# A change to a kernel

A Trainium2 kernel in Tile for eight cores. Each change is traced through the code before it is run; then its result is given, and at the end why.

## The reference

~~~python
import numpy as np
import jax
import jax.numpy as jnp
def _softmax(x, axis=-1):
    return jax.nn.softmax(x, axis=axis)
def _gelu(x):
    return jax.nn.gelu(x, approximate=True)
def _silu(x):
    return jax.nn.silu(x)
def _sigmoid(x):
    return jax.nn.sigmoid(x)
def _layernorm(x, axis=-1, eps=1e-05):
    m = jnp.mean(x, axis=axis, keepdims=True)
    v = jnp.var(x, axis=axis, keepdims=True)
    return (x - m) / jnp.sqrt(v + eps)
def _scatter_add(tgt, idx, src, axis=0):
    return tgt.at[idx].add(src)
def _segment_sum(src, seg, n):
    return jax.ops.segment_sum(src, seg, n)
kernel_name = 'mk_adj_ffn_d1_adj_r2_12a894'
def setup_float32(seed: int=0):
    np.random.seed(seed)
    _w = jnp.asarray
    def _rec_inputs():
        import jax
        import jax.numpy as jnp
        _gk = jax.random.key(0)
        x = -0.0005207 + 1.001 * jax.random.normal(jax.random.fold_in(_gk, 1), (4096, 128), jnp.float32)
        _a = jax.random.bernoulli(jax.random.fold_in(_gk, 2), 0.00195312, (4096, 4096))
        _af = _a.astype(jnp.float32)
        adj = _af
        return (x, adj)
    x, adj = _rec_inputs()
    def _L0_gnn_setup():
        import jax, jax.numpy as jnp
        import numpy as np
        N, M, D = (4096, 4096, 128)
        GAMMA = 0.1
        NEG = -9000000000000000.0
        XAVIER_GAIN = 1.414
        key = jax.random.key(0)
        k1, k2, k3, k4, k5 = jax.random.split(key, 5)
        input1 = jax.random.normal(k1, (N, D), dtype=jnp.float32)
        input2 = jax.random.normal(k2, (M, D), dtype=jnp.float32)
        adj = (jax.random.uniform(k3, (N, M)) < 0.004).astype(jnp.float32)
        std = XAVIER_GAIN * float(np.sqrt(2.0 / (D + 1)))
        a1 = jax.random.normal(k4, (D, 1), dtype=jnp.float32) * std
        a2 = jax.random.normal(k5, (D, 1), dtype=jnp.float32) * std
        return {'input1': input1, 'input2': input2, 'adj': adj, 'a1': a1, 'a2': a2}
    _L0_gnn_all = _L0_gnn_setup()
    _L0_gnn_in = {k: v for k, v in _L0_gnn_all.items() if k in ('input2', 'a1', 'a2')}
    del _L0_gnn_all
    def _L0_ffn_setup():
        import jax, jax.numpy as jnp
        import numpy as np
        IN_CH = 128
        OUT_CH = 128
        key = jax.random.key(0)
        kx, kw, kb = jax.random.split(key, 3)
        x = jax.random.normal(kx, (8, 2048, IN_CH), dtype=jnp.float32)
        bound = 1.0 / np.sqrt(IN_CH)
        weight = jax.random.uniform(kw, (OUT_CH, IN_CH), dtype=jnp.float32, minval=-bound, maxval=bound)
        bias = jax.random.uniform(kb, (OUT_CH,), dtype=jnp.float32, minval=-bound, maxval=bound)
        return {'x': x, 'weight': weight, 'bias': bias}
    _L0_ffn_all = _L0_ffn_setup()
    _L0_ffn_in = {k: v for k, v in _L0_ffn_all.items() if k in ('weight', 'bias')}
    del _L0_ffn_all
    return {'x': x, 'adj': adj, 'L0_gnn_input2': _L0_gnn_in['input2'], 'L0_gnn_a1': _L0_gnn_in['a1'], 'L0_gnn_a2': _L0_gnn_in['a2'], 'L0_ffn_weight': _L0_ffn_in['weight'], 'L0_ffn_bias': _L0_ffn_in['bias']}
def reference_float32(x, adj, L0_gnn_input2, L0_gnn_a1, L0_gnn_a2, L0_ffn_weight, L0_ffn_bias):
    import jax
    import jax.numpy as jnp
    def _L0_gnn_ref(input1, input2, adj, a1, a2):
        import jax, jax.numpy as jnp
        import numpy as np
        N, M, D = (4096, 4096, 128)
        GAMMA = 0.1
        NEG = -9000000000000000.0
        XAVIER_GAIN = 1.414
        e = input1 @ a1 + (input2 @ a2).T
        e = jnp.where(e > 0, e, 0.2 * e)
        att = jnp.where(adj > 0, e, NEG)
        att = jax.nn.softmax(att, axis=1)
        deg = jnp.sum(adj, axis=1, keepdims=True)
        att = att * deg
        att = GAMMA * att + (1.0 - GAMMA) * adj
        return att @ input2
    def _L0_ffn_ref(x, weight, bias):
        import jax, jax.numpy as jnp
        import numpy as np
        IN_CH = 128
        OUT_CH = 128
        return jnp.einsum('bsi,oi->bso', x, weight) + bias
    x = x + _L0_gnn_ref(_layernorm(x, axis=-1), L0_gnn_input2, adj, L0_gnn_a1, L0_gnn_a2)
    x = x + _L0_ffn_ref(_layernorm(x, axis=-1)[None], L0_ffn_weight, L0_ffn_bias)[0]
    return x
_drawn_inputs = setup_float32
def setup_float32(seed=0):
    import zlib
    import numpy as np
    out = dict(_drawn_inputs(seed))
    spreads = {}
    factors = {'L0_ffn_bias': 3.466}
    for name, (base, spread) in spreads.items():
        noise = np.random.default_rng([zlib.crc32(name.encode()), seed]).standard_normal(out[name].shape)
        drawn = base * np.exp(spread * noise) if base else spread * noise
        out[name] = jnp.asarray(drawn.astype(out[name].dtype))
    for name, factor in factors.items():
        out[name] = (out[name] * factor).astype(out[name].dtype)
    return out
def setup_inputs():
    return {k: jnp.asarray(v).astype(jnp.bfloat16) for k, v in setup_float32(0).items()}
def reference(**inputs):
    out = reference_float32(**{k: v.astype(jnp.float32) for k, v in inputs.items()})
    return jax.tree.map(lambda v: v.astype(jnp.bfloat16), out)
~~~

## The kernel

This version passes the check below.

~~~python
import math
import concourse.bass as bass
import concourse.tile as tile
from concourse import mybir
from concourse.masks import make_identity
BF = mybir.dt.bfloat16
F32 = mybir.dt.float32
I32 = mybir.dt.int32
ALU = mybir.AluOpType
ACT = mybir.ActivationFunctionType
AX = mybir.AxisListType
ET = mybir.EngineType
PSUM = bass.MemoryType.PSUM
N_IT = 4
N_JT = 32
LOG_SCALE = 72.0 * math.log(2.0)
LN_EPS = 1e-5
T_LIMIT = 20.0
RHO_LIMIT = 2.0 ** 25
NEG_BIG = -3.0e38
DEN_TINY = 2.0 ** -110
SETS = (range(0, 7), range(7, 12), range(12, 16), range(16, 21), range(21, 26), range(26, 32))
D1, P, D2, A, D3, E = SETS
N_EA, N_EP = 2, 1
CUT = 16
def input_shard_spec():
    return {
        "x": (("core_a", "core_b", "hbm"), None),
        "adj": (("core_a", "core_b", "hbm"), None),
    }
def kernel(tc, ins, outs):
    nc = tc.nc
    x, adj, vin = ins["x"], ins["adj"], ins["L0_gnn_input2"]
    a1, a2, wf, bias = ins["L0_gnn_a1"], ins["L0_gnn_a2"], ins["L0_ffn_weight"], ins["L0_ffn_bias"]
    out = outs[0]
    with (
        tc.tile_pool(name="const", bufs=1) as cp,
        tc.tile_pool(name="big", bufs=1) as bp,
        tc.tile_pool(name="work", bufs=2) as wp,
        tc.tile_pool(name="dram", bufs=1, space=bass.MemoryType.DRAM) as dp,
        tc.tile_pool(name="tp", bufs=2, space=PSUM) as tpp,
        tc.tile_pool(name="acc", bufs=1, space=PSUM) as accp,
        tc.tile_pool(name="misc", bufs=1, space=PSUM) as mp,
        tc.manual_schedule(engines={ET.PE, ET.DVE, ET.Activation, ET.SP, ET.Pool}),
    ):
        nc.scalar.preload_act_table_set("natural_log_exp_and_others")
        xs = cp.tile([128, N_IT, 128], BF, name="xs")
        nc.sync.dma_start(out=xs[:], in_=x[:, :].rearrange("(t p) d -> p t d", p=128))
        a1s = cp.tile([128, 1], BF, name="a1s")
        a2s = cp.tile([128, 1], BF, name="a2s")
        nc.scalar.dma_start(out=a1s[:], in_=a1[:, :])
        nc.scalar.dma_start(out=a2s[:], in_=a2[:, :])
        ws = cp.tile([128, 128], BF, name="ws")
        nc.scalar.dma_start(out=ws[:], in_=wf[:, :])
        bs = cp.tile([1, 128], BF, name="bs")
        nc.scalar.dma_start(out=bs[:], in_=bias[:].rearrange("(a d) -> a d", a=1))
        vT = [bp.tile([128, 1, 2048], BF, name=f"vT{h}") for h in range(2)]
        for h in range(2):
            nc.sync.dma_start_transpose(out=vT[h][:], in_=vin[h * 2048:(h + 1) * 2048, :])
        PIECES = {it: ((0, CUT), (CUT, N_JT)) for it in range(N_IT)}
        aTt = {}
        for it in range(N_IT):
            for lo, hi in PIECES[it]:
                aTt[it, lo] = bp.tile([128, hi - lo, 128], BF, name=f"aT{it}_{lo}")
                nc.sync.dma_start_transpose(out=aTt[it, lo][:], in_=adj[it * 128:(it + 1) * 128, lo * 128:hi * 128])
        def aT(it, lo, hi):
            for a, b in PIECES[it]:
                if a <= lo and hi <= b:
                    return aTt[it, a][:, lo - a:hi - a, :]
        warm = cp.tile([128, 128], BF, name="warm")
        nc.vector.memset(warm[:], -1.0)
        ones = cp.tile([128, 512], BF, name="ones")
        nc.vector.memset(ones[:], 1.0)
        nls = cp.tile([128, 1], F32, name="nls")
        nc.vector.memset(nls[:], -LOG_SCALE)
        epsc = cp.tile([128, 1], F32, name="epsc")
        nc.vector.memset(epsc[:], LN_EPS)
        tiny = cp.tile([128, 1], F32, name="tiny")
        nc.vector.memset(tiny[:], 1e-30)
        tinyd = cp.tile([128, 1], F32, name="tinyd")
        nc.vector.memset(tinyd[:], DEN_TINY * 2.0 ** 40)
        ident = cp.tile([128, 128], BF, name="ident")
        make_identity(nc, ident[:])
        identf = cp.tile([128, 128], F32, name="identf")
        make_identity(nc, identf[:])
        va = []
        for g in range(4):
            vg = bp.tile([128, 8, 130], BF, name=f"va{g}")
            nc.gpsimd.memset(vg[:, :, 128:130], 1.0)
            va.append(vg)
        wm = accp.tile([128, 512], F32, name="wm", tag="acc2")
        def spin(n):
            for _ in range(n):
                nc.tensor.matmul(wm[:, 0:128], lhsT=warm[:], rhs=warm[:], start=True, stop=True)
        spin(21)
        ea = cp.tile([128, N_JT], F32, name="ea")
        eb = cp.tile([128, N_JT], F32, name="eb")
        t_all = cp.tile([128, N_JT], F32, name="t_all")
        t2 = cp.tile([128, N_JT], F32, name="t2")
        tps = mp.tile([128, N_JT], F32, name="tps", tag="m")
        tvs, accs = {}, {}
        def v_cols(jt):
            return vT[jt // 16][:, 0, (jt % 16) * 128:(jt % 16) * 128 + 128]
        def v_dot(g):
            for jt in range(g * 8, g * 8 + 8):
                nc.tensor.matmul(tps[:, jt:jt + 1], lhsT=v_cols(jt), rhs=a2s[:],
                                 start=(jt == 0), stop=(jt % 8 == 7), skip_group_check=True)
        def v_back(g, bs=range(8)):
            if g not in tvs:
                tvs[g] = tpp.tile([128, 1024], BF, name="tv", tag="tp")
            for b in bs:
                nc.tensor.transpose(tvs[g][:, b * 128:(b + 1) * 128], v_cols(g * 8 + b), ident[:])
        def v_aug(g, eng=None):
            src = tvs[g][:].rearrange("p (b d) -> p b d", b=8)
            if eng is None:
                nc.scalar.activation(va[g][:, :, 0:128], src, ACT.Copy)
            else:
                eng.tensor_copy(out=va[g][:, :, 0:128], in_=src)
        def v_exp(lo, hi):
            hs = slice(lo, hi)
            nc.scalar.activation(ea[:, hs], tps[:, hs], ACT.Exp, bias=nls[:])
            nc.scalar.activation(eb[:, hs], tps[:, hs], ACT.Exp, bias=nls[:], scale=0.2)
        def product(it, jts, lhs, reg, first, last):
            if it not in accs:
                accs[it] = accp.tile([128, 512], F32, name=f"acc{it}", tag=f"acc{it}")
            for jt in jts:
                nc.tensor.matmul(accs[it][:, reg * 256:reg * 256 + 129], lhsT=lhs(jt),
                                 rhs=va[jt // 8][:, jt % 8, 0:129],
                                 start=(first and jt == 0), stop=(last and jt == N_JT - 1), skip_group_check=True)
        LO, HI = range(0, CUT), range(CUT, N_JT)
        def agg(it, jts=range(N_JT)):
            product(it, jts, lambda jt: aT(it, jt, jt + 1)[:, 0, :], 0, True, True)
        st = cp.tile([128, N_IT, 6], F32, name="st")
        mv = cp.tile([128, N_IT, 2], F32, name="mv")
        rs = cp.tile([128, N_IT], F32, name="rs")
        sc = cp.tile([128, 2, N_IT], F32, name="sc")
        sb = cp.tile([128, 2, N_IT], BF, name="sb")
        xT = cp.tile([128, 512], BF, name="xT")
        rho = cp.tile([128, 512], BF, name="rho")
        chk = cp.tile([128, 2], F32, name="chk")
        xmb = cp.tile([128, N_IT, 128], F32, name="xmb")
        x0 = cp.tile([128, N_IT, 128], F32, name="x0")
        us = [bp.tile([128, len(r), 512], BF, name=f"u{r[0]}") for r in SETS]
        def u(jt):
            for r, t in zip(SETS, us):
                if jt in r:
                    return t[:, jt - r[0], :]
        def upper(eng, jts):
            for jt in jts:
                eng.tensor_scalar(out=u(jt), in0=rho[:], scalar1=ea[:, jt:jt + 1], scalar2=eb[:, jt:jt + 1],
                                  op0=ALU.mult, op1=ALU.max)
        def upper_act(jts):
            lrs = [wp.tile([128, 512], F32, name="lr", bufs=4) for _ in jts]
            for jt, lr in zip(jts, lrs):
                nc.scalar.activation(lr[:], sp[:], ACT.Relu, bias=t_all[:, jt:jt + 1])
            for jt, lr in zip(jts, lrs):
                nc.scalar.activation(u(jt), lr[:], ACT.Exp, scale=0.8, bias=t2[:, jt:jt + 1])
        misc = accp.tile([128, 512], F32, name="misc", tag="acc3")
        bb = cp.tile([128, 128], F32, name="bb")
        wT = cp.tile([128, 128], BF, name="wT")
        tx = tpp.tile([128, 1024], BF, name="tx", tag="tp")
        for t in range(N_IT):
            nc.tensor.transpose(tx[:, t * 128:(t + 1) * 128], xs[:, t, :], ident[:])
        nc.tensor.matmul(misc[:, 260:261], lhsT=warm[:], rhs=a1s[:], start=True, stop=True)
        for t in range(N_IT):
            nc.vector.bn_stats(out=st[:, t, :], in_=xs[:, t, :])
        for t in range(N_IT):
            nc.vector.bn_aggr(out=mv[:, t, :], in_=st[:, t, :])
        nc.scalar.activation(xT[:], tx[:, 0:512], ACT.Copy)
        nc.scalar.activation(rs[:], mv[:, :, 1], ACT.Ln, bias=epsc[:])
        nc.scalar.activation(rs[:], rs[:], ACT.Exp, scale=-0.5)
        spin(7)
        for t in range(N_IT):
            nc.tensor.matmul(misc[:, 256 + t:257 + t], lhsT=xT[:, t * 128:(t + 1) * 128], rhs=a1s[:], start=True, stop=True)
        spin(6)
        wst = cp.tile([128, 1], F32, name="wst")
        wc = cp.tile([128, 128], BF, name="wc")
        nc.scalar.activation(wc[:], ws[:], ACT.Copy, scale=1.0 / 128.0, accum_out=wst[:])
        nc.gpsimd.tensor_scalar(out=wc[:], in0=ws[:], scalar1=wst[:], scalar2=None, op0=ALU.subtract)
        nc.vector.scalar_tensor_tensor(out=sc[:, 0, :], in0=mv[:, :, 0], scalar=misc[:, 260:261], in1=misc[:, 256:260],
                                       op0=ALU.mult, op1=ALU.add)
        nc.vector.tensor_tensor(out=sc[:, 1, :], in0=sc[:, 0, :], in1=rs[:], op=ALU.mult)
        nc.vector.tensor_tensor(out=sb[:, 0, :], in0=sc[:, 0, :], in1=rs[:], op=ALU.mult)
        nc.vector.tensor_tensor(out=sb[:, 1, :], in0=sc[:, 1, :], in1=sb[:, 0, :], op=ALU.subtract)
        def center(eng, its):
            for it in its:
                eng.tensor_scalar(out=x0[:, it, :], in0=xs[:, it, :], scalar1=mv[:, it, 0:1], scalar2=None,
                                  op0=ALU.subtract)
        def mean_bias(its):
            for it in its:
                nc.gpsimd.tensor_scalar(out=xmb[:, it, :], in0=bb[:], scalar1=mv[:, it, 0:1], scalar2=None,
                                        op0=ALU.add)
        v_dot(0)
        v_back(0)
        v_exp(0, 8)
        sp = mp.tile([128, 512], F32, name="sp", tag="sp")
        for h in range(2):
            for t in range(N_IT):
                nc.tensor.matmul(sp[:, t * 128:(t + 1) * 128], lhsT=sb[:, h, t:t + 1].broadcast_to([128, 128]),
                                 rhs=ident[:], start=(h == 0 and t == 0), stop=(h == 1), skip_group_check=True)
        v_dot(1)
        nc.tensor.matmul(misc[:, 128:256], lhsT=ones[0:1, 0:128], rhs=bs[:], start=True, stop=True)
        v_aug(0, nc.vector)
        center(nc.vector, range(0, 2))
        v_back(1)
        nc.scalar.activation(rho[:], sp[:], ACT.Exp, scale=0.8, accum_out=chk[:, 0:1])
        v_aug(1)
        v_dot(2)
        v_dot(3)
        v_back(2)
        okc = cp.tile([128, 2], BF, name="okc")
        flag = cp.tile([1, 1], I32, name="flag")
        upper(nc.vector, range(0, 2))
        nc.vector.tensor_reduce(out=chk[:, 1:2], in_=tps[:], axis=AX.X, op=ALU.max, apply_absolute_value=True)
        upper(nc.vector, range(2, 3))
        nc.vector.tensor_scalar(out=okc[:, 0:1], in0=chk[:, 1:2], scalar1=T_LIMIT, scalar2=None, op0=ALU.is_le)
        nc.vector.scalar_tensor_tensor(out=okc[:, 1:2], in0=chk[:, 0:1], scalar=RHO_LIMIT, in1=okc[:, 0:1],
                                       op0=ALU.is_le, op1=ALU.mult)
        v_exp(8, 32)
        nc.scalar.activation(t_all[:], tps[:], ACT.Copy)
        v_back(3)
        nc.tensor.matmul(misc[0:1, 0:1], lhsT=okc[:, 1:2], rhs=ones[:, 0:1], start=True, stop=True)
        upper(nc.gpsimd, P)
        upper(nc.gpsimd, E[N_EA:N_EA + N_EP])
        upper(nc.vector, range(3, 4))
        nc.vector.tensor_scalar(out=flag[:], in0=misc[0:1, 0:1], scalar1=127.5, scalar2=None, op0=ALU.is_lt)
        upper(nc.vector, D1[4:])
        nc.vector.tensor_scalar(out=t2[:], in0=t_all[:], scalar1=0.2, scalar2=-LOG_SCALE, op0=ALU.mult, op1=ALU.add)
        agg(0, LO)
        tw = tpp.tile([128, 1024], BF, name="tw", tag="tp")
        nc.tensor.transpose(tw[:, 0:128], wc[:], ident[:])
        v_aug(2)
        nc.scalar.activation(bb[:], misc[:, 128:256], ACT.Copy)
        v_aug(3)
        mean_bias(range(0, 2))
        upper_act(A[:2])
        upper_act(A[2:])
        nc.scalar.activation(wT[:], tw[:, 0:128], ACT.Copy)
        upper_act(E[:N_EA])
        unsafe = nc.values_load(flag[0:1, 0:1], engines=[ET.DVE, ET.SP, ET.Activation], min_val=0, max_val=1)
        with tc.If(unsafe > 0):
            t_dram = dp.tile([4096], F32, name="t_dram")
            m_dram = dp.tile([512], F32, name="m_dram")
            with tc.tile_pool(name="slow", bufs=1) as fp:
                nc.sync.dma_start(out=t_dram[:].rearrange("(c p) -> p c", p=128), in_=t_all[:])
                s_bc = fp.tile([128, 512], F32, name="s_bc")
                nc.scalar.activation(s_bc[:], sp[:], ACT.Copy)
                t_bc = fp.tile([128, 1024], F32, name="t_bc")
                rows = fp.tile([128, 1024], BF, name="rows")
                pen = fp.tile([128, 1024], F32, name="pen")
                mt = fp.tile([128, N_IT, 4], F32, name="mt")
                for g in range(4):
                    gs = slice(g * 1024, (g + 1) * 1024)
                    nc.sync.dma_start(out=t_bc[:], in_=t_dram[gs].rearrange("(a n) -> a n", a=1).broadcast_to([128, 1024]))
                    for it in range(N_IT):
                        nc.sync.dma_start(out=rows[:], in_=adj[it * 128:(it + 1) * 128, gs])
                        nc.vector.tensor_scalar(out=pen[:], in0=rows[:], scalar1=0.0, scalar2=NEG_BIG,
                                                op0=ALU.is_le, op1=ALU.mult)
                        nc.vector.tensor_tensor(out=pen[:], in0=pen[:], in1=t_bc[:], op=ALU.add)
                        nc.vector.tensor_reduce(out=mt[:, it, g:g + 1], in_=pen[:], axis=AX.X, op=ALU.max)
                mt2 = fp.tile([128, N_IT], F32, name="mt2")
                nc.vector.tensor_reduce(out=mt2[:], in_=mt[:], axis=AX.X, op=ALU.max)
                nc.sync.dma_start(out=m_dram[:].rearrange("(t p) -> p t", p=128), in_=mt2[:])
                m = fp.tile([128, 512], F32, name="m")
                nc.sync.dma_start(out=m[:], in_=m_dram[:].rearrange("(a n) -> a n", a=1).broadcast_to([128, 512]))
                nc.vector.tensor_tensor(out=m[:], in0=m[:], in1=s_bc[:], op=ALU.add)
                nc.vector.scalar_tensor_tensor(out=m[:], in0=m[:], scalar=0.2, in1=m[:], op0=ALU.mult, op1=ALU.max)
                for jt in range(N_JT):
                    z = fp.tile([128, 512], F32, name="z")
                    nc.vector.tensor_scalar(out=z[:], in0=s_bc[:], scalar1=t_all[:, jt:jt + 1], scalar2=None, op0=ALU.add)
                    nc.vector.scalar_tensor_tensor(out=z[:], in0=z[:], scalar=0.2, in1=z[:], op0=ALU.mult, op1=ALU.max)
                    nc.vector.tensor_tensor(out=z[:], in0=z[:], in1=m[:], op=ALU.subtract)
                    nc.vector.tensor_scalar(out=z[:], in0=z[:], scalar1=0.0, scalar2=-200.0, op0=ALU.min, op1=ALU.max)
                    nc.scalar.activation(z[:], z[:], ACT.Exp, bias=nls[:])
                    nc.vector.tensor_copy(out=u(jt), in_=z[:])
        ys, qs = {}, {}
        def epi_y(it):
            qs[it] = wp.tile([128, 2], F32, name="q", bufs=4)
            ys[it] = wp.tile([128, 128], F32, name="y", bufs=4)
            if it == N_IT - 1:
                nc.vector.scalar_tensor_tensor(out=ys[it][:], in0=accs[it][:, 0:128], scalar=0.9, in1=x0[:, it, :],
                                               op0=ALU.mult, op1=ALU.add)
            else:
                nc.scalar.activation(ys[it][:], accs[it][:, 0:128], ACT.Copy, scale=0.9)
            last = it == N_IT - 1
            if not last:
                epi_q(it)
        def epi_q(it):
            last = it == N_IT - 1
            nc.scalar.activation(qs[it][:, 0:1], accs[it][:, 128:129], ACT.Ln, scale=0.1 * (1.0 if last else 2.0 ** 40),
                                 bias=tiny[:])
            if last:
                nc.scalar.activation(qs[it][:, 0:1], qs[it][:, 0:1], ACT.Exp, scale=-1.0)
        def epi_yx(it):
            nc.gpsimd.tensor_tensor(out=ys[it][:], in0=ys[it][:], in1=x0[:, it, :], op=ALU.add)
        mine = bp.tile([128, N_IT, 128], BF, name="mine")
        every = bp.tile([128, N_IT, 1024], BF, name="every")
        w = [bp.tile([128, N_JT, 128], BF, name=f"w{it}") for it in range(N_IT)]
        def weights(it, lo, hi):
            for r, t in zip(SETS, us):
                if lo in r:
                    nc.vector.tensor_tensor(out=w[it][:, lo:hi, :], in0=aT(it, lo, hi),
                                            in1=t[:, lo - r[0]:hi - r[0], it * 128:(it + 1) * 128], op=ALU.min)
        def att(it, jts):
            product(it, jts, lambda jt: w[it][:, jt, :], 1, False, True)
        zs, rss, svs, zTs = {}, {}, {}, {}
        incs = []
        def epi_c(it):
            q, den = qs[it], accs[it][:, 384:385]
            if it < N_IT - 1:
                nc.scalar.activation(q[:, 1:2], den, ACT.Ln, bias=tinyd[:], scale=2.0 ** 40)
                nc.scalar.activation(q[:, 1:2], q[:, 1:2], ACT.Exp, scale=-1.0, bias=q[:, 0:1])
            else:
                nc.vector.tensor_scalar(out=q[:, 1:2], in0=den, scalar1=DEN_TINY, scalar2=q[:, 0:1],
                                        op0=ALU.max, op1=ALU.mult)
                nc.vector.reciprocal(out=q[:, 1:2], in_=q[:, 1:2])
        def epi_z(it):
            z = zs[it] = wp.tile([128, 128], F32, name="z", bufs=4)
            if it < 2:
                cn = wp.tile([128, 128], F32, name="cn")
                nc.scalar.activation(cn[:], accs[it][:, 256:384], ACT.Copy, scale=qs[it][:, 1:2])
                nc.gpsimd.tensor_tensor(out=z[:], in0=cn[:], in1=ys[it][:], op=ALU.add)
            else:
                nc.vector.scalar_tensor_tensor(out=z[:], in0=accs[it][:, 256:384], scalar=qs[it][:, 1:2],
                                               in1=ys[it][:], op0=ALU.mult, op1=ALU.add)
        def epi_x(it):
            nc.gpsimd.tensor_tensor(out=xmb[:, it, :], in0=zs[it][:], in1=xmb[:, it, :], op=ALU.add)
        def epi_bn(it):
            svs[it] = wp.tile([128, 8], F32, name="sv", bufs=4)
            nc.vector.bn_stats(out=svs[it][:, 0:6], in_=zs[it][:])
        def epi_ag(it):
            nc.vector.bn_aggr(out=svs[it][:, 6:8], in_=svs[it][:, 0:6])
        def epi_t(it):
            t = tpp.tile([128, 512], F32, name="zT", tag="tp")
            nc.tensor.transpose(t[:, 0:128], zs[it][:], identf[:])
            zTs[it] = wp.tile([128, 128], BF, name="zTs", bufs=4)
            if it < N_IT - 1:
                nc.scalar.activation(zTs[it][:], t[:, 0:128], ACT.Copy)
            else:
                nc.vector.tensor_copy(out=zTs[it][:], in_=t[:, 0:128])
        def epi_r(it):
            r = rss[it] = wp.tile([128, 1], F32, name="rr", bufs=4)
            nc.scalar.activation(r[:], svs[it][:, 7:8], ACT.Ln, bias=epsc[:])
            nc.scalar.activation(r[:], r[:], ACT.Exp, scale=-0.5)
        def epi_f(it):
            nc.tensor.matmul(accs[it][:, 0:128], lhsT=zTs[it][:], rhs=wT[:], start=True, stop=True)
        def wts(it, r):
            weights(it, r[0], r[-1] + 1)
        def step(it, r):
            wts(it, r)
            att(it, r)
        def upper_safe(r):
            with tc.If(unsafe == 0):
                upper(nc.vector, r)
        step(0, D1[:3])
        step(0, D1[3:])
        agg(0, HI)
        upper_safe(D2)
        step(0, D2)
        upper_safe(D3)
        agg(1, LO)
        step(1, D1)
        step(1, D2)
        step(0, D3)
        agg(1, HI)
        step(1, D3)
        step(0, A)
        step(1, A)
        agg(2, LO)
        step(0, P)
        step(1, P)
        epi_y(0)
        epi_yx(0)
        epi_y(1)
        epi_yx(1)
        center(nc.gpsimd, range(2, N_IT))
        upper_safe(E[N_EA + N_EP:])
        agg(2, HI)
        epi_y(2)
        epi_yx(2)
        step(0, E)
        epi_c(0)
        epi_z(0)
        epi_x(0)
        step(1, E)
        epi_c(1)
        epi_z(1)
        epi_x(1)
        step(2, D1)
        step(2, P)
        step(2, D2)
        step(2, A)
        agg(3, LO)
        step(2, D3)
        wts(2, E)
        wts(3, D1)
        wts(3, P)
        epi_bn(0)
        epi_ag(0)
        epi_bn(1)
        epi_ag(1)
        epi_r(0)
        epi_r(1)
        agg(3, HI)
        epi_t(0)
        epi_t(1)
        att(2, E)
        epi_f(0)
        epi_f(1)
        with tc.collective(replica_groups=[list(range(8))], shared_outs=[every[:]], sems=N_IT) as cc:
            def epi_o(it):
                if it == 2:
                    fr = wp.tile([128, 128], F32, name="fr")
                    nc.scalar.activation(fr[:], accs[it][:, 0:128], ACT.Copy, scale=rss[it][:])
                    nc.gpsimd.tensor_tensor(out=mine[:, it, :], in0=fr[:], in1=xmb[:, it, :], op=ALU.add)
                else:
                    nc.vector.scalar_tensor_tensor(out=mine[:, it, :], in0=accs[it][:, 0:128], scalar=rss[it][:],
                                                   in1=xmb[:, it, :], op0=ALU.mult, op1=ALU.add)
                incs.append(cc.remote_dma_broadcast_einops(every[:, it], mine[:, it], remote_sem=cc.sems[it],
                                                           repeat="R (a b) f -> S (R a) (b f)", sizes={"a": 16, "b": 8}))
            wts(3, D2)
            epi_y(3)
            wts(3, A)
            epi_o(0)
            epi_o(1)
            mean_bias(range(2, N_IT))
            epi_q(3)
            epi_c(2)
            att(3, D1)
            att(3, P)
            att(3, D2)
            att(3, A)
            step(3, D3)
            wts(3, E)
            epi_z(2)
            epi_x(2)
            epi_bn(2)
            epi_ag(2)
            epi_t(2)
            epi_r(2)
            att(3, E)
            epi_f(2)
            epi_o(2)
            epi_c(3)
            epi_z(3)
            epi_x(3)
            epi_bn(3)
            epi_ag(3)
            epi_r(3)
            epi_t(3)
            epi_f(3)
            epi_o(3)
            for it in range(N_IT):
                cc.wait_inc(cc.sems[it], incs[it], acquire=[every[:, it]])
                nc.sync.dma_start(out=out[:, :].rearrange("(r t a b) d -> t r a (b d)", r=8, a=16, b=8)[it],
                                  in_=every[:, it])
~~~

## The check

Each version is built for the chip and then run in the instruction-level simulator with its race detector on. The run must end, and the outputs must be finite and agree with the reference within bounds. A version can fail by a data race, a semaphore race, a deadlock, NaN or inf, wrong values, a read of memory that it has not written, or a refusal by the build. The simulator fills memory that was never written with NaN and refuses most reads of bytes that still belong to an earlier tile. Tile gives a tile its slot at its first write; tiles of one tag take their slots in the order in which the code first writes them, while other ready work may be reordered; a deadlock over slots is found when the kernel is built. The race detector takes semaphore waits and drains, with what follows from them, as order. Queue order serves between TensorE's matmuls and transposes, except in the row-tile case below; on another engine it does not order a compute instruction's write after an earlier compute instruction's read, whatever the distance. It also counts as data races, when nothing orders them, two engines on one PSUM bank and 32-partition quadrant, reads included; two matmuls from different row tiles of one tiling mode into one bank and quadrant; and two Pool instructions in which different Q7 cores both read or both write the same 16 partitions, the cores being counted from each operand's start partition. A wait on an engine's compute instruction covers its earlier compute instructions. Most reads of SBUF or PSUM bytes last written under another tensor's name are refused, padding included.

## Change 1, to the kernel above

~~~diff
--- before.py
+++ after.py
@@ -19,9 +19,9 @@
 RHO_LIMIT = 2.0 ** 25
 NEG_BIG = -3.0e38
 DEN_TINY = 2.0 ** -110
-SETS = (range(0, 7), range(7, 12), range(12, 16), range(16, 21), range(21, 26), range(26, 32))
-D1, P, D2, A, D3, E = SETS
-N_EA, N_EP = 2, 1
+SETS = (range(0, 7), range(7, 10), range(10, 14), range(14, 16), range(16, 20), range(20, 24), range(24, 32))
+D1, P1, A1, D2, P2, A2, D3 = SETS
+X_HI, X_LO = 1.109375, 1.0 / 0.9 - 1.109375
 CUT = 16
 def input_shard_spec():
     return {
@@ -59,8 +59,9 @@
             nc.sync.dma_start_transpose(out=vT[h][:], in_=vin[h * 2048:(h + 1) * 2048, :])
         PIECES = {it: ((0, CUT), (CUT, N_JT)) for it in range(N_IT)}
         aTt = {}
-        for it in range(N_IT):
-            for lo, hi in PIECES[it]:
+        for h in range(2):
+            for it in range(N_IT):
+                lo, hi = PIECES[it][h]
                 aTt[it, lo] = bp.tile([128, hi - lo, 128], BF, name=f"aT{it}_{lo}")
                 nc.sync.dma_start_transpose(out=aTt[it, lo][:], in_=adj[it * 128:(it + 1) * 128, lo * 128:hi * 128])
         def aT(it, lo, hi):
@@ -75,14 +76,19 @@
         nc.vector.memset(nls[:], -LOG_SCALE)
         epsc = cp.tile([128, 1], F32, name="epsc")
         nc.vector.memset(epsc[:], LN_EPS)
-        tiny = cp.tile([128, 1], F32, name="tiny")
-        nc.vector.memset(tiny[:], 1e-30)
+        epsz = cp.tile([128, 1], F32, name="epsz")
+        nc.vector.memset(epsz[:], LN_EPS / 0.81)
+        rb = cp.tile([128, 1], F32, name="rb")
+        nc.vector.memset(rb[:], 40.0 * math.log(2.0) - math.log(9.0))
         tinyd = cp.tile([128, 1], F32, name="tinyd")
         nc.vector.memset(tinyd[:], DEN_TINY * 2.0 ** 40)
         ident = cp.tile([128, 128], BF, name="ident")
         make_identity(nc, ident[:])
         identf = cp.tile([128, 128], F32, name="identf")
         make_identity(nc, identf[:])
+        idx = cp.tile([128, 2, 128], BF, name="idx")
+        nc.vector.tensor_scalar(out=idx[:, 0, :], in0=ident[:], scalar1=X_HI, scalar2=None, op0=ALU.mult)
+        nc.vector.tensor_scalar(out=idx[:, 1, :], in0=ident[:], scalar1=X_LO, scalar2=None, op0=ALU.mult)
         va = []
         for g in range(4):
             vg = bp.tile([128, 8, 130], BF, name=f"va{g}")
@@ -97,7 +103,7 @@
         eb = cp.tile([128, N_JT], F32, name="eb")
         t_all = cp.tile([128, N_JT], F32, name="t_all")
         t2 = cp.tile([128, N_JT], F32, name="t2")
-        tps = mp.tile([128, N_JT], F32, name="tps", tag="m")
+        tps = mp.tile([128, 512], F32, name="tps", tag="m")
         tvs, accs = {}, {}
         def v_cols(jt):
             return vT[jt // 16][:, 0, (jt % 16) * 128:(jt % 16) * 128 + 128]
@@ -120,16 +126,25 @@
             hs = slice(lo, hi)
             nc.scalar.activation(ea[:, hs], tps[:, hs], ACT.Exp, bias=nls[:])
             nc.scalar.activation(eb[:, hs], tps[:, hs], ACT.Exp, bias=nls[:], scale=0.2)
-        def product(it, jts, lhs, reg, first, last):
-            if it not in accs:
-                accs[it] = accp.tile([128, 512], F32, name=f"acc{it}", tag=f"acc{it}")
+        aggs, atts = {}, {}
+        def product(it, jts, lhs, dst, first, last):
             for jt in jts:
-                nc.tensor.matmul(accs[it][:, reg * 256:reg * 256 + 129], lhsT=lhs(jt),
-                                 rhs=va[jt // 8][:, jt % 8, 0:129],
+                nc.tensor.matmul(dst, lhsT=lhs(jt), rhs=va[jt // 8][:, jt % 8, 0:129],
                                  start=(first and jt == 0), stop=(last and jt == N_JT - 1), skip_group_check=True)
         LO, HI = range(0, CUT), range(CUT, N_JT)
-        def agg(it, jts=range(N_JT)):
-            product(it, jts, lambda jt: aT(it, jt, jt + 1)[:, 0, :], 0, True, True)
+        def agg(it, jts):
+            if it not in aggs:
+                t = accp.tile([128, 512], F32, name=f"acc{it}", tag=f"acc{it}")
+                aggs[it] = t[:, 0:129]
+                if it < N_IT - 1:
+                    atts[it] = t[:, 256:385]
+                else:
+                    atts[it] = mp.tile([128, 512], F32, name="att", tag="m")[:, 0:129]
+            product(it, jts, lambda jt: aT(it, jt, jt + 1)[:, 0, :], aggs[it], True, True)
+            if jts[0] == 0:
+                for h in range(2):
+                    nc.tensor.matmul(aggs[it][:, 0:128], lhsT=idx[:, h, :], rhs=xs[:, it, :], start=False, stop=False,
+                                     skip_group_check=True)
         st = cp.tile([128, N_IT, 6], F32, name="st")
         mv = cp.tile([128, N_IT, 2], F32, name="mv")
         rs = cp.tile([128, N_IT], F32, name="rs")
@@ -139,7 +154,6 @@
         rho = cp.tile([128, 512], BF, name="rho")
         chk = cp.tile([128, 2], F32, name="chk")
         xmb = cp.tile([128, N_IT, 128], F32, name="xmb")
-        x0 = cp.tile([128, N_IT, 128], F32, name="x0")
         us = [bp.tile([128, len(r), 512], BF, name=f"u{r[0]}") for r in SETS]
         def u(jt):
             for r, t in zip(SETS, us):
@@ -182,14 +196,6 @@
         nc.vector.tensor_tensor(out=sc[:, 1, :], in0=sc[:, 0, :], in1=rs[:], op=ALU.mult)
         nc.vector.tensor_tensor(out=sb[:, 0, :], in0=sc[:, 0, :], in1=rs[:], op=ALU.mult)
         nc.vector.tensor_tensor(out=sb[:, 1, :], in0=sc[:, 1, :], in1=sb[:, 0, :], op=ALU.subtract)
-        def center(eng, its):
-            for it in its:
-                eng.tensor_scalar(out=x0[:, it, :], in0=xs[:, it, :], scalar1=mv[:, it, 0:1], scalar2=None,
-                                  op0=ALU.subtract)
-        def mean_bias(its):
-            for it in its:
-                nc.gpsimd.tensor_scalar(out=xmb[:, it, :], in0=bb[:], scalar1=mv[:, it, 0:1], scalar2=None,
-                                        op0=ALU.add)
         v_dot(0)
         v_back(0)
         v_exp(0, 8)
@@ -201,42 +207,37 @@
         v_dot(1)
         nc.tensor.matmul(misc[:, 128:256], lhsT=ones[0:1, 0:128], rhs=bs[:], start=True, stop=True)
         v_aug(0, nc.vector)
-        center(nc.vector, range(0, 2))
         v_back(1)
         nc.scalar.activation(rho[:], sp[:], ACT.Exp, scale=0.8, accum_out=chk[:, 0:1])
         v_aug(1)
         v_dot(2)
         v_dot(3)
-        v_back(2)
         okc = cp.tile([128, 2], BF, name="okc")
         flag = cp.tile([1, 1], I32, name="flag")
         upper(nc.vector, range(0, 2))
-        nc.vector.tensor_reduce(out=chk[:, 1:2], in_=tps[:], axis=AX.X, op=ALU.max, apply_absolute_value=True)
+        nc.vector.tensor_reduce(out=chk[:, 1:2], in_=tps[:, 0:N_JT], axis=AX.X, op=ALU.max, apply_absolute_value=True)
         upper(nc.vector, range(2, 3))
         nc.vector.tensor_scalar(out=okc[:, 0:1], in0=chk[:, 1:2], scalar1=T_LIMIT, scalar2=None, op0=ALU.is_le)
         nc.vector.scalar_tensor_tensor(out=okc[:, 1:2], in0=chk[:, 0:1], scalar=RHO_LIMIT, in1=okc[:, 0:1],
                                        op0=ALU.is_le, op1=ALU.mult)
         v_exp(8, 32)
-        nc.scalar.activation(t_all[:], tps[:], ACT.Copy)
-        v_back(3)
+        nc.scalar.activation(t_all[:], tps[:, 0:N_JT], ACT.Copy)
         nc.tensor.matmul(misc[0:1, 0:1], lhsT=okc[:, 1:2], rhs=ones[:, 0:1], start=True, stop=True)
-        upper(nc.gpsimd, P)
-        upper(nc.gpsimd, E[N_EA:N_EA + N_EP])
+        upper(nc.gpsimd, P1)
+        upper(nc.gpsimd, P2)
         upper(nc.vector, range(3, 4))
         nc.vector.tensor_scalar(out=flag[:], in0=misc[0:1, 0:1], scalar1=127.5, scalar2=None, op0=ALU.is_lt)
+        nc.vector.tensor_scalar(out=t2[:], in0=t_all[:], scalar1=0.2, scalar2=-LOG_SCALE, op0=ALU.mult, op1=ALU.add)
         upper(nc.vector, D1[4:])
-        nc.vector.tensor_scalar(out=t2[:], in0=t_all[:], scalar1=0.2, scalar2=-LOG_SCALE, op0=ALU.mult, op1=ALU.add)
+        upper_act(A1[:2])
+        upper_act(A1[2:])
         agg(0, LO)
-        tw = tpp.tile([128, 1024], BF, name="tw", tag="tp")
-        nc.tensor.transpose(tw[:, 0:128], wc[:], ident[:])
+        v_back(2)
+        v_back(3)
         v_aug(2)
-        nc.scalar.activation(bb[:], misc[:, 128:256], ACT.Copy)
         v_aug(3)
-        mean_bias(range(0, 2))
-        upper_act(A[:2])
-        upper_act(A[2:])
-        nc.scalar.activation(wT[:], tw[:, 0:128], ACT.Copy)
-        upper_act(E[:N_EA])
+        upper_act(A2[:2])
+        upper_act(A2[2:])
         unsafe = nc.values_load(flag[0:1, 0:1], engines=[ET.DVE, ET.SP, ET.Activation], min_val=0, max_val=1)
         with tc.If(unsafe > 0):
             t_dram = dp.tile([4096], F32, name="t_dram")
@@ -273,58 +274,43 @@
                     nc.vector.tensor_scalar(out=z[:], in0=z[:], scalar1=0.0, scalar2=-200.0, op0=ALU.min, op1=ALU.max)
                     nc.scalar.activation(z[:], z[:], ACT.Exp, bias=nls[:])
                     nc.vector.tensor_copy(out=u(jt), in_=z[:])
-        ys, qs = {}, {}
-        def epi_y(it):
-            qs[it] = wp.tile([128, 2], F32, name="q", bufs=4)
-            ys[it] = wp.tile([128, 128], F32, name="y", bufs=4)
-            if it == N_IT - 1:
-                nc.vector.scalar_tensor_tensor(out=ys[it][:], in0=accs[it][:, 0:128], scalar=0.9, in1=x0[:, it, :],
-                                               op0=ALU.mult, op1=ALU.add)
-            else:
-                nc.scalar.activation(ys[it][:], accs[it][:, 0:128], ACT.Copy, scale=0.9)
-            last = it == N_IT - 1
-            if not last:
-                epi_q(it)
-        def epi_q(it):
-            last = it == N_IT - 1
-            nc.scalar.activation(qs[it][:, 0:1], accs[it][:, 128:129], ACT.Ln, scale=0.1 * (1.0 if last else 2.0 ** 40),
-                                 bias=tiny[:])
-            if last:
-                nc.scalar.activation(qs[it][:, 0:1], qs[it][:, 0:1], ACT.Exp, scale=-1.0)
-        def epi_yx(it):
-            nc.gpsimd.tensor_tensor(out=ys[it][:], in0=ys[it][:], in1=x0[:, it, :], op=ALU.add)
         mine = bp.tile([128, N_IT, 128], BF, name="mine")
         every = bp.tile([128, N_IT, 1024], BF, name="every")
         w = [bp.tile([128, N_JT, 128], BF, name=f"w{it}") for it in range(N_IT)]
-        def weights(it, lo, hi):
-            for r, t in zip(SETS, us):
-                if lo in r:
+        def wts(it, r):
+            lo, hi = r[0], r[-1] + 1
+            for rr, t in zip(SETS, us):
+                if lo in rr:
                     nc.vector.tensor_tensor(out=w[it][:, lo:hi, :], in0=aT(it, lo, hi),
-                                            in1=t[:, lo - r[0]:hi - r[0], it * 128:(it + 1) * 128], op=ALU.min)
+                                            in1=t[:, lo - rr[0]:hi - rr[0], it * 128:(it + 1) * 128], op=ALU.min)
         def att(it, jts):
-            product(it, jts, lambda jt: w[it][:, jt, :], 1, False, True)
-        zs, rss, svs, zTs = {}, {}, {}, {}
+            product(it, jts, lambda jt: w[it][:, jt, :], atts[it], it == N_IT - 1, True)
+        def step(it, r):
+            wts(it, r)
+            att(it, r)
+        def upper_safe(r):
+            with tc.If(unsafe == 0):
+                upper(nc.vector, r)
+        qs, nds, zs, rss, svs, zTs = {}, {}, {}, {}, {}, {}
         incs = []
         def epi_c(it):
-            q, den = qs[it], accs[it][:, 384:385]
+            q = qs[it] = wp.tile([128, 1], F32, name="q", bufs=4)
+            nds[it] = wp.tile([128, 128], F32, name="nd", bufs=4)
+            den = atts[it][:, 128:129]
             if it < N_IT - 1:
-                nc.scalar.activation(q[:, 1:2], den, ACT.Ln, bias=tinyd[:], scale=2.0 ** 40)
-                nc.scalar.activation(q[:, 1:2], q[:, 1:2], ACT.Exp, scale=-1.0, bias=q[:, 0:1])
+                nc.scalar.activation(q[:], den, ACT.Ln, bias=tinyd[:], scale=2.0 ** 40)
+                nc.scalar.activation(q[:], q[:], ACT.Exp, scale=-1.0, bias=rb[:])
             else:
-                nc.vector.tensor_scalar(out=q[:, 1:2], in0=den, scalar1=DEN_TINY, scalar2=q[:, 0:1],
-                                        op0=ALU.max, op1=ALU.mult)
-                nc.vector.reciprocal(out=q[:, 1:2], in_=q[:, 1:2])
+                nc.vector.tensor_scalar(out=q[:], in0=den, scalar1=DEN_TINY, scalar2=9.0, op0=ALU.max, op1=ALU.mult)
+                nc.vector.reciprocal(out=q[:], in_=q[:])
+            nc.scalar.activation(nds[it][:], atts[it][:, 0:128], ACT.Copy, scale=q[:])
         def epi_z(it):
             z = zs[it] = wp.tile([128, 128], F32, name="z", bufs=4)
-            if it < 2:
-                cn = wp.tile([128, 128], F32, name="cn")
-                nc.scalar.activation(cn[:], accs[it][:, 256:384], ACT.Copy, scale=qs[it][:, 1:2])
-                nc.gpsimd.tensor_tensor(out=z[:], in0=cn[:], in1=ys[it][:], op=ALU.add)
-            else:
-                nc.vector.scalar_tensor_tensor(out=z[:], in0=accs[it][:, 256:384], scalar=qs[it][:, 1:2],
-                                               in1=ys[it][:], op0=ALU.mult, op1=ALU.add)
+            nc.vector.scalar_tensor_tensor(out=z[:], in0=nds[it][:], scalar=aggs[it][:, 128:129],
+                                           in1=aggs[it][:, 0:128], op0=ALU.mult, op1=ALU.add)
         def epi_x(it):
-            nc.gpsimd.tensor_tensor(out=xmb[:, it, :], in0=zs[it][:], in1=xmb[:, it, :], op=ALU.add)
+            nc.scalar.activation(xmb[:, it, :], zs[it][:], ACT.Copy, scale=0.9)
+            nc.gpsimd.tensor_tensor(out=xmb[:, it, :], in0=bb[:], in1=xmb[:, it, :], op=ALU.add)
         def epi_bn(it):
             svs[it] = wp.tile([128, 8], F32, name="sv", bufs=4)
             nc.vector.bn_stats(out=svs[it][:, 0:6], in_=zs[it][:])
@@ -340,111 +326,101 @@
                 nc.vector.tensor_copy(out=zTs[it][:], in_=t[:, 0:128])
         def epi_r(it):
             r = rss[it] = wp.tile([128, 1], F32, name="rr", bufs=4)
-            nc.scalar.activation(r[:], svs[it][:, 7:8], ACT.Ln, bias=epsc[:])
+            nc.scalar.activation(r[:], svs[it][:, 7:8], ACT.Ln, bias=epsz[:])
             nc.scalar.activation(r[:], r[:], ACT.Exp, scale=-0.5)
         def epi_f(it):
-            nc.tensor.matmul(accs[it][:, 0:128], lhsT=zTs[it][:], rhs=wT[:], start=True, stop=True)
-        def wts(it, r):
-            weights(it, r[0], r[-1] + 1)
-        def step(it, r):
-            wts(it, r)
-            att(it, r)
-        def upper_safe(r):
-            with tc.If(unsafe == 0):
-                upper(nc.vector, r)
-        step(0, D1[:3])
-        step(0, D1[3:])
+            nc.tensor.matmul(aggs[it][:, 0:128], lhsT=zTs[it][:], rhs=wT[:], start=True, stop=True)
+        step(0, D1)
+        agg(1, LO)
+        upper_safe(D2)
+        step(1, D1)
+        step(0, D2)
+        step(1, D2)
+        upper_safe(D3[:3])
+        agg(2, LO)
+        step(2, D1)
+        step(0, A1)
+        step(0, P1)
+        step(1, A1)
+        step(1, P1)
+        tw = tpp.tile([128, 1024], BF, name="tw", tag="tp")
+        nc.tensor.transpose(tw[:, 0:128], wc[:], ident[:])
+        nc.scalar.activation(wT[:], tw[:, 0:128], ACT.Copy)
+        nc.scalar.activation(bb[:], misc[:, 128:256], ACT.Copy)
+        agg(3, LO)
+        step(2, A1)
+        step(2, P1)
+        step(2, D2)
+        step(3, D1)
+        step(3, A1)
+        step(3, P1)
+        step(3, D2)
+        upper_safe(D3[3:])
         agg(0, HI)
-        upper_safe(D2)
-        step(0, D2)
-        upper_safe(D3)
-        agg(1, LO)
-        step(1, D1)
-        step(1, D2)
+        step(0, P2)
         step(0, D3)
+        step(0, A2)
+        epi_c(0)
         agg(1, HI)
+        step(1, P2)
         step(1, D3)
-        step(0, A)
-        step(1, A)
-        agg(2, LO)
-        step(0, P)
-        step(1, P)
-        epi_y(0)
-        epi_yx(0)
-        epi_y(1)
-        epi_yx(1)
-        center(nc.gpsimd, range(2, N_IT))
-        upper_safe(E[N_EA + N_EP:])
-        agg(2, HI)
-        epi_y(2)
-        epi_yx(2)
-        step(0, E)
-        epi_c(0)
+        step(1, A2)
+        epi_c(1)
+        wts(2, P2)
+        wts(2, D3)
         epi_z(0)
         epi_x(0)
-        step(1, E)
-        epi_c(1)
-        epi_z(1)
-        epi_x(1)
-        step(2, D1)
-        step(2, P)
-        step(2, D2)
-        step(2, A)
-        agg(3, LO)
-        step(2, D3)
-        wts(2, E)
-        wts(3, D1)
-        wts(3, P)
         epi_bn(0)
+        wts(2, A2)
         epi_ag(0)
-        epi_bn(1)
-        epi_ag(1)
         epi_r(0)
-        epi_r(1)
-        agg(3, HI)
+        agg(2, HI)
+        att(2, P2)
         epi_t(0)
-        epi_t(1)
-        att(2, E)
+        att(2, D3)
         epi_f(0)
-        epi_f(1)
+        att(2, A2)
         with tc.collective(replica_groups=[list(range(8))], shared_outs=[every[:]], sems=N_IT) as cc:
             def epi_o(it):
                 if it == 2:
                     fr = wp.tile([128, 128], F32, name="fr")
-                    nc.scalar.activation(fr[:], accs[it][:, 0:128], ACT.Copy, scale=rss[it][:])
+                    nc.scalar.activation(fr[:], aggs[it][:, 0:128], ACT.Copy, scale=rss[it][:])
                     nc.gpsimd.tensor_tensor(out=mine[:, it, :], in0=fr[:], in1=xmb[:, it, :], op=ALU.add)
                 else:
-                    nc.vector.scalar_tensor_tensor(out=mine[:, it, :], in0=accs[it][:, 0:128], scalar=rss[it][:],
+                    nc.vector.scalar_tensor_tensor(out=mine[:, it, :], in0=aggs[it][:, 0:128], scalar=rss[it][:],
                                                    in1=xmb[:, it, :], op0=ALU.mult, op1=ALU.add)
                 incs.append(cc.remote_dma_broadcast_einops(every[:, it], mine[:, it], remote_sem=cc.sems[it],
                                                            repeat="R (a b) f -> S (R a) (b f)", sizes={"a": 16, "b": 8}))
-            wts(3, D2)
-            epi_y(3)
-            wts(3, A)
+            wts(3, P2)
+            wts(3, D3)
+            epi_z(1)
+            epi_x(1)
+            epi_bn(1)
+            wts(3, A2)
+            epi_ag(1)
+            epi_r(1)
+            epi_c(2)
             epi_o(0)
-            epi_o(1)
-            mean_bias(range(2, N_IT))
-            epi_q(3)
-            epi_c(2)
-            att(3, D1)
-            att(3, P)
-            att(3, D2)
-            att(3, A)
-            step(3, D3)
-            wts(3, E)
+            att(3, P2)
+            epi_t(1)
+            att(3, D3)
+            epi_f(1)
+            att(3, A2)
             epi_z(2)
             epi_x(2)
             epi_bn(2)
+            epi_o(1)
             epi_ag(2)
+            epi_r(2)
+            epi_c(3)
+            agg(3, HI[:8])
             epi_t(2)
-            epi_r(2)
-            att(3, E)
+            agg(3, HI[8:])
             epi_f(2)
-            epi_o(2)
-            epi_c(3)
             epi_z(3)
             epi_x(3)
             epi_bn(3)
+            epi_o(2)
             epi_ag(3)
             epi_r(3)
             epi_t(3)
~~~

### Trace

1. Hunks in diff order:
   - `SETS` is recut into seven ranges: D1 0-6, P1 7-9, A1 10-13, D2 14-15, P2 16-19, A2 20-23, D3 24-31. `X_HI` and `X_LO` are added.
   - The adjacency transposes now go half by half.
   - `tiny` goes; `epsz`, `rb` and `idx` come in.
   - `tps` widens to 512 columns in tag `m`.
   - `product` takes a destination. `agg` makes `aggs`/`atts`, with row tile 3's attention sum in tag `m`, and adds x through two matmuls.
   - `x0`, `center` and `mean_bias` go.
   - `v_back(2)`, `v_back(3)`, `tw` and the `bb` copy move later.
   - `ys` and `cn` go; `nds` comes in. `epi_c`, `epi_z`, `epi_x` and `epi_r` are rewritten, and the step schedule is reordered.

2. Does every u tile get written before `wts` reads it?
   - D1: `upper` covers 0-1, 2, 3, then `D1[4:]` = 4-6.
   - P1 and P2: Pool.
   - A1 and A2: two `upper_act` pairs each.
   - D2: `upper_safe(D2)` precedes `step(0, D2)`.
   - D3: `D3[:3]` = 24-26 and `D3[3:]` = 27-31 precede `step(0, D3)`.

   The slow branch rewrites all 32. `t2` is now computed ahead of the first `upper_act(A1[:2])`, and `t_all` ahead of that. All 32 are covered.

3. Do the ranges stay inside one adjacency piece? `CUT` is 16. D2 ends at 16 and P2 starts there, so `aT` never falls through to None. Under `for h in range(2)`, `PIECES[it][h]` gives (0,16) then (16,32), so all eight `aTt` tiles are filled.

4. Attention coverage per row tile:
   - it 0: D1, D2, A1, P1, P2, D3, A2.
   - it 1: the same.
   - it 2: D1, A1, P1, D2, P2, D3, A2.
   - it 3: D1, A1, P1, D2, P2, D3, A2.

   Each sums to 7+3+4+2+4+4+8 = 32 products. The aggregate has LO and HI for each; for 3, HI is split as `HI[:8]` (16-23) and `HI[8:]` (24-31). The x term is guarded by `jts[0] == 0`, so it is added once.

5. Accumulation bits. For it < 3, columns 0:129 and 256:385 share a bank. `agg(it, LO)` issues the only start, at jt 0, and it stands before the first `att(it)`: `agg(0, LO)` before `step(0, D1)`, and likewise 1 and 2. Attention's first matmul has start False, finds clear bits and overwrites, which is the idiom the Trainium skill's page on PSUM allows for disjoint columns. For it 3 the attention sum is in its own bank, and `it == N_IT - 1` with jt 0 in `step(3, D1)` starts it. The x matmuls write 0:128 after jt 0-15 have set those bits, so they add and leave column 128 as the degree.

6. A new pattern: the stop flag falls at jt 31, in D3, and A2 (20-23) follows without start. Does that lose a sum? The PSUM page gives `last_mm` no effect on the hardware: the bits stay set until the next start. `skip_group_check=True` is on these calls. A2 therefore adds, and `epi_c` reads after it.

7. Slots. The first writes under tag `tp`, two buffers, are tx, tv0, tv1, tv2, tv3, tw, zT0 to zT3.
   - tv2 and tv3 need tv0 and tv1 released; `v_aug(0)` and `v_aug(1)` stand earlier.
   - tw needs tv2 released: `v_aug(2)` is earlier.
   - zT0 needs `v_aug(3)`, and zT1 needs the `wT` copy; both are earlier.
   - acc2: `wm`'s last spin is well before `agg(2, LO)`.
   - acc3: `misc` has its last reader in the `bb` copy, written just before `agg(3, LO)`.
   - `m`: the readers of `tps` (`v_exp`, the reduce, `t_all`) all precede `step(3, D1)`.
   - `lr`: eight tiles over four buffers; A1's exponentials precede A2's Relus.

   Every release stands earlier in code than the write that needs it, so no cycle forms. PSUM banks: 2 + 4 + 2 = 8.

8. Is `misc[:, 128:256]` still intact at the later `bb` copy? The flag matmul on `misc[0:1, 0:1]` starts a group, but a start clears bits and not data, and no later matmul touches those columns. The bias row survives.

9. Algebra of z. Before: x − mean + 0.9·agg + 0.1·deg·num/den. Now z' = agg + x/0.9 + deg·num/(9·den), and 0.9·z' is the same without the mean shift.
   - `X_HI` is 1 + 14/128, exact in bf16; `X_LO` is about 0.001736, whose rounding is negligible.
   - `epi_c` gives exp(−ln(2^40·den + tinyd) + 40 ln 2 − ln 9) = 1/(9·den).
   - Row tile 3 uses max, times 9, reciprocal.
   - `epi_z` multiplies by the degree in column 128.

   The scale agrees.

10. Layernorm. 0.9(z'−m)/sqrt(0.81·var + eps) equals (z'−m)/sqrt(var + eps/0.81), which is `epsz`. The mean falls out because `wc` is centred. `epi_x` forms 0.9·z' + `bb`, which is x plus bias with no mean to restore. `mean_bias` is therefore not missed.

11. Can NaN arise on an empty row? Then den = 0, num = 0 and deg = 0. `tinyd` is 2^-70, so q is 2^110/9, finite, and 0·q = 0. For tile 3, 9·2^-110 has a finite reciprocal.

12. Operands of `epi_z`: in0 is `nds` in SBUF, in1 is PSUM, and the scalar pointer is PSUM. The limit of one PSUM tensor input does not count pointer scalars. `epi_x` gives Pool only `bb` and `xmb`, both SBUF; `ACT.Copy` with a [128,1] scale was already used for `fr`.

13. Bank conflicts: ACT reads `atts[0]` and DVE reads `aggs[0]` in one bank, and PE later writes it in `epi_f(0)`. They are slices of one tile, and Tile serialises two engines on one bank within a tensor. For tile 3, ACT/DVE on `m` and PE on acc3 are in different banks, so `epi_c(3)` beside `agg(3, HI[:8])` is legal.

14. Order of the tails:
    - `epi_z(0)` follows `agg(0, HI)` and `epi_c(0)`.
    - `epi_f` follows `epi_z` and `epi_t` for each tile, so its start, which overwrites 0:128, comes after the reads.
    - `epi_o` runs 0, 1, 2, 3, so `incs[it]` matches `cc.sems[it]`, and each has its `epi_r` and `epi_x` earlier.

    Removed names (`accs`, `tiny`, `x0`, `ys`, `A`, `E`) have no remaining use.

15. Space: `x0` (2 KiB), `ys` (2 KiB) and `cn` (1 KiB) go; `nd` (2 KiB) and `idx` (0.5 KiB) come. The total shrinks.

16. No fault was found. The riskiest new access is the attention sum continued by A2 after the stop at jt 31, closed by start False onto set bits. Next is tile 3's sum in the slot of `tps`, closed by `start=(first and jt == 0)` and by every `tps` reader standing earlier. A pass is forecast, with residual doubt in builder checks not visible here.

Verdict before the run: it passes the check (chance of passing: 85 in 100).

### Result

The version passed the check.

## Why change 1 passed

A near version gave wrong values:

~~~text
AssertionError: relative error 6.218627e-01 > 2e-2
assert 0.6218627103342584 < 0.02
~~~

From that version to this one:

~~~diff
--- before.py
+++ after.py
@@ -285,5 +285,5 @@
                                             in1=t[:, lo - rr[0]:hi - rr[0], it * 128:(it + 1) * 128], op=ALU.min)
         def att(it, jts):
-            product(it, jts, lambda jt: w[it][:, jt, :], atts[it], True, True)
+            product(it, jts, lambda jt: w[it][:, jt, :], atts[it], it == N_IT - 1, True)
         def step(it, r):
             wts(it, r)
~~~

The easiest place to break was the bank that row tiles 0 to 2 share between two sums: `aggs[it] = t[:, 0:129]` and `atts[it] = t[:, 256:385]`. The line that keeps it right is `product(it, jts, lambda jt: w[it][:, jt, :], atts[it], it == N_IT - 1, True)`. For those tiles attention never starts a group. Its first matmul finds bits that the aggregate's start at jt 0 cleared, and overwrites.

The near version passed `True` for every tile. `start=(first and jt == 0)` then fires in `step(it, D1)`, after `agg(it, LO)` has put jt 0 to 15 and the x term into columns 0:129. By the Trainium skill's page on PSUM, which supplies the deciding rule, a start clears the written-bits of the whole 2 KiB bank in the quadrants written, not the data. The first matmul of `agg(it, HI)` therefore overwrites: the LO half of adjacency, x/0.9 and the LO part of the degree are lost in three of four row tiles. That fits a finite relative error of 6.218627e-01 with no race report. Row tile 3 needs the start, since its sum lies alone in the `att` tile under tag `m`.

On a chip. No chip run of this version is shown, and a pass in the simulator leaves that open.

The trace in hindsight. The forecast was right. Step 5 decided it: aggregate start first, attention without start for tiles 0 to 2, with start for tile 3 alone; the near version's run, with the issue order unchanged, confirms that this flag matters. Its "the only start" counts the products alone: `epi_f(it)` also starts in that bank, after both sums have been read, as step 14 notes. Step 16 ranked the stop at jt 31 as riskiest and closed it with "start False onto set bits"; the true sharper risk was the `first` argument on the shared bank, which step 5 had already closed. Step 14's "each has its `epi_r` and `epi_x` earlier" holds for all four tiles; for 3 the last hunk prints `epi_x(3)` and `epi_r(3)`, and `epi_o(3)` follows in the unprinted tail, unchanged from the kernel above. The pass settles the doubt over builder checks.

To carry over. When two accumulation groups are open at once in one PSUM bank and quadrant, check in issue order that only the first matmul of the two has the start flag, and that a group moved to a bank of its own gains one.
